# A change to a kernel

A Trainium2 kernel in raw Bass. Each change is traced through the code before it is run; then its result is given, and at the end why.

## The inputs

The reference program's inputs, by name, type and shape:

~~~text
x: float32 [3125, 256]
src: int32 [53125]
dst: int32 [53125]
edge_attr_128: float32 [53125, 128]
edge_weight: float32 [53125]
L0_gnn_Wn: float32 [256, 256]
L0_gnn_bn: float32 [256]
L0_gnn_We: float32 [256, 128]
L0_gnn_be: float32 [256]
L0_gnn_attn: float32 [1, 1, 256]
L0_ffn_Wg: float32 [256, 8]
L0_ffn_bg: float32 [8]
L0_ffn_W1: float32 [8, 256, 512]
L0_ffn_b1: float32 [8, 512]
L0_ffn_W2: float32 [8, 512, 256]
L0_ffn_b2: float32 [8, 256]
L1_gnn_W: float32 [256, 256]
L1_gnn_bias: float32 [256]
L1_gnn_gamma: float32 [256]
L1_gnn_beta: float32 [256]
L1_ffn_W_gat: float32 [256, 16]
L1_ffn_att_src: float32 [4, 4]
L1_ffn_att_dst: float32 [4, 4]
L1_ffn_b_gat: float32 [16]
L1_ffn_ln_gamma: float32 [16]
L1_ffn_ln_beta: float32 [16]
L1_ffn_W1: float32 [4, 256, 512]
L1_ffn_b1: float32 [4, 512]
L1_ffn_W2: float32 [4, 512, 256]
L1_ffn_b2: float32 [4, 256]
L1_ffn_edge_index: int32 [2, 32768]
~~~

## The kernel

This version passes the check below. Parts that the changes do not touch are left out, as marked.

~~~python
import itertools
import math
from contextlib import ExitStack
import concourse.bass as bass
import concourse.mybir as mybir
import numpy as np
F32, BF16, I32, U32 = mybir.dt.float32, mybir.dt.bfloat16, mybir.dt.int32, mybir.dt.uint32
ALU = mybir.AluOpType
ACT = mybir.ActivationFunctionType
AX = mybir.AxisListType
P = 128
N = 3125
# ... lines 13 to 21 left out
BG = 6
NCP = NC + BG
RING = 4
KB = -(-NC // BG) + 1
# ... lines 26 to 28 left out
BIG = 1.0e30
# ... lines 30 to 39 left out
GRING = 16
AHEAD = 6
SELF = 1 << 14
EBLOCKS = NC // BG + 1 + NT
ES = EBLOCKS * BG
# ... lines 45 to 50 left out
def emit_layernorm_project(nc, S, tag, w, n_out, keep_xT, sink, table=None, table_sb=None, before=None):
# ... lines 52 to 55 left out
    with ExitStack() as ctx:
        sb = lambda n, s, d: ctx.enter_context(nc.sbuf_tensor(tag + n, s, d))
# ... lines 58 to 66 left out
        def _(v):
            if before is not None:
                before(v)
            v.sem_inc(sunk, U)
            with v.Fori(0, OUT) as o:
# ... lines 72 to 90 left out
        def _(act):
            nc.scalar.preload_act_table(ACT.Sqrt)
            act.sem_inc(xt_ready, U)
            with act.Fori(0, OUT) as o:
# ... lines 95 to 97 left out
                for i in range(U):
                    act.wait_ge(transposed, (o + 1) * U + i + 1)
                    ins = nc.scalar.copy(xT[:, i, :], tp[:, i % SLOTS, 0:D])
                    if keep_xT:
                        ins = nc.scalar.copy(S.xnT[:, :, bass.ds(o * (U * P) + i * P, P)],
# ... lines 103 to 105 left out
        def _(pe):
            for each in (transposed, projected):
                pe.sem_inc(each, U)
            with pe.Fori(0, OUT) as o:
# ... lines 110 to 126 left out
        if table is not None:
            @block.sync
            def _(sp):
                rows = table.rearrange("(t p) d -> p t d", p=P)
                width = table.shape[1]
                with sp.Fori(0, OUT) as o:
# ... lines 133 to 136 left out
def emit_setup(nc, S, A):
# ... lines 138 to 141 left out
    with ExitStack() as ctx:
        sb = lambda n, s, d: ctx.enter_context(nc.sbuf_tensor("su_" + n, s, d))
# ... lines 144 to 148 left out
        be = sb("be", [P, KD], F32)
        dsti = sb("dsti", [P, NCP], I32)
        tilei = sb("tilei", [P, NCP], I32)
# ... lines 152 to 159 left out
        spj = sb("spj", [P, NC], I32)
# ... lines 161 to 164 left out
        def _(pool):
            nc.gpsimd.iota(S.iota[:], [[1, NP]], base=0, channel_multiplier=0,
                           allow_small_or_imprecise_dtypes=True).then_inc(made, 1)
            nc.gpsimd.iota(S.lane[:], [[1, 1]], base=0, channel_multiplier=1,
# ... lines 169 to 173 left out
        def _(sp):
            for dst, src in ((dsti[:], A["dst_pc"]), (S.src[:], A["src_pc"]), (spj[:], A["src_pj"]),
# ... lines 176 to 182 left out
                with nc.allow_non_contiguous_dma(reason="a few vectors, one element to a partition"):
# ... lines 184 to 188 left out
        def _(v):
            v.wait_ge(made, 2)
            nc.vector.tensor_scalar(S.ident[:], S.iota[:, 0:P], S.lane[:, 0:1], None, ALU.is_equal)
            nc.vector.tensor_scalar(S.identb[:], S.iota[:, 0:P], S.lane[:, 0:1], None, ALU.is_equal)
            nc.vector.tensor_scalar(S.tri[:], S.iota[:, 0:P], S.lane[:, 0:1], None, ALU.is_gt)
            nc.vector.tensor_copy(S.iotab[:], S.iota[:, 0:P])
# ... lines 195 to 197 left out
            nc.vector.tensor_scalar(S.countdown[:], S.iota[:, 0:NE0], -1.0, float(NE0), ALU.mult, ALU.add)
# ... lines 199 to 201 left out
            nc.vector.tensor_copy(S.dstf[:], dsti[:])
# ... lines 203 to 213 left out
            nc.vector.tensor_tensor(S.src_tile[:], S.srct[:, 0:NC].unsqueeze(2).to_broadcast([P, NC, NT]),
                                    S.iota[:, 0:NT].unsqueeze(1).to_broadcast([P, NC, NT]), ALU.is_equal)
# ... lines 216 to 226 left out
            nc.vector.tensor_scalar(key[:, 0, :], S.iota[:, 0:NC], 1.0, None, ALU.add)
            nc.vector.tensor_scalar(key[:, 1, :], S.iota[:, 0:NC], -1.0, float(NC), ALU.mult, ALU.add)
# ... lines 229 to 235 left out
            nc.vector.tensor_scalar(starts[:], S.iota[:, 0:KB], float(BG), None, ALU.mult)
            nc.vector.tensor_scalar(cnt[:, 1:2], ends[:, 1:2], -1.0, float(NC), ALU.mult, ALU.add)
            v.drain()
            nc.vector.tensor_scalar(cnt[:, 1:2], cnt[:, 1:2], float(NC - BG), None, ALU.min)
# ... lines 240 to 272 left out
def emit_edge_scores(nc, S, A, scatter, rec, rec_dram):
# ... lines 274 to 277 left out
    with ExitStack() as ctx:
        sb = lambda n, s, d: ctx.enter_context(nc.sbuf_tensor("es_" + n, s, d))
# ... lines 280 to 286 left out
        posi, lanei = sb("posi", [P, NC], I32), sb("lanei", [P, NC], I32)
# ... lines 288 to 296 left out
        GB = BG * P
# ... lines 298 to 300 left out
        def _(sp):
            sp.wait_ge(filled, 1)
            sp.dma_start(rec_dram.rearrange("(p c) r -> p c r", p=P), S.erec_sb[:]).then_inc(emptied, 16)
            with sp.Fori(0, NPIECE // 2) as o:
# ... lines 305 to 313 left out
        def _(pool):
# ... lines 315 to 317 left out
            issued = itertools.count()
# ... lines 319 to 325 left out
        def _(v):
# ... lines 327 to 336 left out
            v.sem_inc(read, 2)
            v.sem_inc(tile_read, 1)
# ... lines 339 to 344 left out
            nc.vector.tensor_scalar(starts[:], S.iota[:, 0:KB], float(GB), None, ALU.mult)
            nc.vector.tensor_tensor(tile_hot[:], S.srct[:, 0:NC].unsqueeze(1).to_broadcast([P, NT, NC]),
                                    S.iota[:, 0:NT].unsqueeze(2).to_broadcast([P, NT, NC]), ALU.is_equal)
            v.drain().then_inc(hots, 1)
            nc.vector.tensor_scalar(lanei[:], S.src[:, 0:NC], P - 1, None, ALU.bitwise_and)
            nc.vector.tensor_copy(rec[:, 1:NC + 1, 1], S.dstf[:, 0:NC])
# ... lines 351 to 372 left out
            with v.Fori(0, NPIECE // 2) as o:
                for i in range(2):
# ... lines 375 to 377 left out
                    rank_tile(o * 3 + i)
                    if i == 1:
                        rank_tile(o * 3 + 2)
                    v.wait_ge(mm, 2 * o + i + 1)
                    c = o * (2 * PIECE) + i * PIECE
                    nc.vector.tensor_tensor(
                        picked[:].rearrange("p (a c) t -> p a (c t)", a=2), ps[i][:, 0:2, 0:HALF * NT],
                        S.src_tile[:, bass.ds(c, PIECE), :].rearrange("p (a c) t -> p a (c t)", a=2), ALU.mult)
                    v.drain()
                    nc.vector.tensor_reduce(S.score[:, bass.ds(c, PIECE)], picked[:], AX.X, ALU.add)
                    v.drain()
                    nc.vector.tensor_tensor(S.score[:, bass.ds(c, PIECE)], S.score[:, bass.ds(c, PIECE)],
                                            ps[i][:, 2, 0:PIECE], ALU.add)
                    v.drain().then_inc(read, 1)
            with v.Fori(NT - 1, NT) as t:
                rank_tile(t)
            v.drain()
            nc.vector.tensor_copy(S.eranges[:], row[:])
            nc.vector.tensor_copy(posi[:], pos[:])
            v.drain()
            nc.vector.tensor_scalar(lanei[:], posi[:], P - 1, None, ALU.bitwise_and)
            v.drain()
            nc.vector.tensor_scalar(posi[:], posi[:], 7, None, ALU.logical_shift_right)
            nc.vector.tensor_copy(part[:], lanei[:])
            v.drain()
            nc.vector.tensor_copy(pos[:], posi[:])
            v.drain()
            nc.vector.scalar_tensor_tensor(part[:], part[:], float(ES), pos[:], ALU.mult, ALU.add)
            v.drain()
            nc.vector.tensor_copy(rec[:, 1:NC + 1, 0], part[:])
            nc.vector.memset(S.score[:, NC:NCP], 0.0)
            nc.vector.tensor_scalar(S.score[:, 0:NC], S.score[:, 0:NC], S.bias_attn[:, 0:1], None, ALU.add)
            v.drain()
            nc.vector.tensor_scalar(picked[:, 0:17, :].rearrange("p c t -> p (c t)")[:, 0:NC], S.score[:, 0:NC], 0.01, None, ALU.mult)
            v.drain()
            nc.vector.tensor_tensor(S.score[:, 0:NC], S.score[:, 0:NC],
                                    picked[:, 0:17, :].rearrange("p c t -> p (c t)")[:, 0:NC], ALU.max)
            v.drain()
        @block.tensor
        def _(pe):
            def rank_tile(t):
                pe.wait_ge(tile_read, t + 1)
                counts = tile_hot[:, bass.ds(t, 1), :].rearrange("p a c -> p (a c)")
                nc.tensor.matmul(psr[:, 0:NC], trib[:], counts, start=True, stop=True)
                nc.tensor.matmul(pst[:, 0:NC], onesb[:], counts, start=True, stop=True).then_inc(ranked, 1)
            pe.wait_ge(split, 1)
            pe.wait_ge(hots, 1)
            with pe.Fori(0, NPIECE // 2) as o:
                for i in range(2):
                    rank_tile(o * 3 + i)
                    pe.wait_ge(read, 2 * o + i + 1)
                    pe.wait_ge(arrived[i], 32 * o + 32)
                    for c in range(PIECE):
                        nc.tensor.matmul(ps[i][:, 2, c:c + 1], ea[:, i, c * P:(c + 1) * P], S.we_attn[:, 0:1],
                                         start=True, stop=True).then_inc(step, 1)
                    if i == 1:
                        rank_tile(o * 3 + 2)
                    pe.wait_ge(hot, 2 * o + i + 1)
                    for c in range(PIECE):
                        for k in range(3):
                            ins = nc.tensor.matmul(ps[i][:, c // HALF, (c % HALF) * NT:(c % HALF + 1) * NT],
                                                   onehot[:, i, c * P:(c + 1) * P], parts[:, k, :],
                                                   start=(k == 0), stop=(k == 2))
                        ins.then_inc(step if c < PIECE - 1 else mm, 1)
            with pe.Fori(NT - 1, NT) as t:
                rank_tile(t)
def tile_range(nc, eng, S, t):
    word = eng.value_load(S.ranges[0:1, bass.ds(t, 1)], min_val=2 * PACK, max_val=NT * KB * PACK)
    return eng.snap(word // PACK), eng.snap(word % PACK)
def chunk_of(nc, eng, g, g0, c0):
    return eng.snap(nc.s_assert_within(c0 + (g - g0) * BG, 0, NC, skip_runtime_bounds_check_because=
                                       "a tile's blocks end within a block of its last chunk"))
def slot_of(nc, eng, g, blocks, size):
    return eng.snap(nc.s_assert_within(g * size, 0, (blocks - 1) * size, skip_runtime_bounds_check_because=
                                       "whole blocks of all tiles are at most so many"))
def emit_aggregate(nc, S, tag, table, softmax):
    sem = S.sem
    gathered = [sem(f"{tag}_g{i}") for i in range(BG)]
    indexed, agg_done, masked, weighed = sem(tag + "_idx"), sem(tag + "_agg"), sem(tag + "_msk"), sem(tag + "_w")
    best, best_t, negs, negs_w, closed, evac = (sem(f"{tag}_{n}") for n in ("best", "bestT", "negs", "negsW", "closed", "evac"))
# ... lines 458 to 470 stand in the diff
        negm = sb("negm", [P, P], F32)
        rden = sb("rden", [P, 1], F32)
        relu = sb("relu", [P, D], F32)
        ps = ctx.enter_context(nc.psum_tensor(tag + "ps", [P, 2 * 512], F32))
        psT = ctx.enter_context(nc.psum_tensor(tag + "psT", [P, 512], F32))
        psM = ctx.enter_context(nc.psum_tensor(tag + "psM", [P, 512], F32))
        block = ctx.enter_context(nc.Block())
        source = S.src if softmax else S.esource
        class Tiles:
            def __init__(self, eng, who):
                self.eng = eng
                self.start, self.stop, self.first = (eng.alloc_register(f"{tag}_{who}_{n}") for n in ("start", "stop", "first"))
                eng.reg_mov(self.stop, 0)
            def load(self, t):
                if softmax:
                    self.next, self.next_first = tile_range(nc, self.eng, S, t)
                else:
                    self.next = self.eng.value_load(S.eranges[0:1, bass.ds(t + 1, 1)], min_val=0, max_val=EBLOCKS)
            def step(self):
                self.eng.reg_mov(self.start, self.stop)
                self.eng.reg_mov(self.stop, self.next)
                if softmax:
                    self.eng.reg_mov(self.first, self.next_first)
                    self.block, self.at = self.eng.snap(self.start), self.eng.snap(self.first)
            def blocks(self):
                return self.eng.Fori(self.start, self.stop)
            def first_block(self):
                return self.eng.Fori(self.block, self.block + 1)
            def other_blocks(self):
                return self.eng.Fori(self.block + 1, self.stop)
            def chunk(self, g):
                if softmax:
# ... lines 503 to 529 stand in the diff
            def find_max(t):
                pe.wait_ge(best, t + 1)
                nc.tensor.transpose(psT[:, 0:P], top1[:], S.ident[:]).then_inc(best_t, 1)
            def spread_max(t):
                pe.wait_ge(negs, t + 1)
                nc.tensor.matmul(psM[:, 0:P], S.ones[:, 0:P], diag[:], start=True, stop=True).then_inc(negs_w, 1)
            def open_tile(t):
                tiles.load(t)
                tiles.step()
                pe.wait_ge(evac, t + 1)
                nc.tensor.matmul(sum_of(t), S.zeros[0:1, 0:P], S.iota[0:1, 0:width], start=True, stop=False)
            def add_blocks(t, blocks):
                with blocks as g:
                    for i in range(BG):
                        pe.wait_ge(gathered[i], g * 16 + 16)
                        pe.wait_ge(weighed, (g + RING - 1) * BG + i + 2)
                        nc.tensor.matmul(sum_of(t), w[:, i, :], rows[:, i, 0:width],
                                         start=False, stop=False).then_inc(agg_done, 1)
            def close_tile(t):
                nc.tensor.matmul(sum_of(t), S.zeros[0:1, 0:P], S.iota[0:1, 0:width],
                                 start=False, stop=True).then_inc(closed, 1)
            if softmax:
                find_max(0)
                spread_max(0)
                with pe.Fori(0, NT - 1) as t:
                    find_max(t + 1)
                    open_tile(t)
                    add_blocks(t, tiles.first_block())
                    spread_max(t + 1)
                    add_blocks(t, tiles.other_blocks())
                    close_tile(t)
                open_tile(NT - 1)
                add_blocks(NT - 1, tiles.blocks())
                close_tile(NT - 1)
            else:
                with pe.Fori(0, NT) as t:
                    open_tile(t)
                    add_blocks(t, tiles.blocks())
                    close_tile(t)
        if not softmax:
            @block.vector
            def _(v):
                v.sem_inc(weighed, (RING - 1) * BG + 1)
                v.sem_inc(evac, 2)
                tiles = Tiles(v, "v")
                with v.Fori(0, NT) as t:
                    tiles.load(t)
                    tiles.step()
# ... lines 578 to 584 stand in the diff
                    nc.vector.tensor_tensor(S.agg[:, bass.ds(t * D, D)], ps[:, bass.ds(t % 2 * 512, D)], S.bias_row[:], ALU.add
                                            ).then_inc(evac, 1)
            @block.scalar
            def _(act):
# ... lines 589 to 594 stand in the diff
            v.sem_inc(evac, 2)
            ahead, middle, tiles = Tiles(v, "scan"), Tiles(v, "mid"), Tiles(v, "v")
            def pass_on():
                tiles.next, tiles.next_first = middle.stop, middle.first
# ... lines 599 to 607 stand in the diff
                nc.vector.memset(top[:], -BIG)
# ... lines 609 to 622 stand in the diff
                v.wait_ge(best_t, t + 1)
                nc.vector.tensor_reduce(m[:], psT[:, 0:P], AX.X, ALU.max)
                v.drain()
                nc.vector.tensor_scalar(m[:], m[:], -0.1 * BIG, -1.0, ALU.max, ALU.mult)
                v.drain()
                nc.vector.tensor_scalar(diag[:], S.ident[:], m[:, 0:1], None, ALU.mult).then_inc(negs, 1)
            def keep_max(t):
                v.wait_ge(negs_w, t + 1)
                nc.vector.tensor_copy(negm[:], psM[:, 0:P])
                v.drain()
# ... lines 633 to 640 stand in the diff
                                                   negm[:].unsqueeze(1).to_broadcast([P, BG, P]), ALU.mult, ALU.add
                                                   ).then_inc(masked, 1)
                    v.drain()
            def finish_tile(t, n):
                at = t % 2 * 512
                v.wait_ge(closed, n)
                nc.vector.tensor_scalar(rden[:], ps[:, bass.ds(at + D, 1)], 1e-16, None, ALU.add)
                v.drain()
                nc.vector.reciprocal(rden[:], rden[:])
                v.drain()
                nc.vector.tensor_scalar(relu[:], ps[:, bass.ds(at, D)], rden[:, 0:1], 0.0, ALU.mult, ALU.max).then_inc(evac, 1)
                v.drain()
                nc.vector.tensor_tensor(S.x[:, bass.ds(t * D, D)], S.x[:, bass.ds(t * D, D)], relu[:], ALU.add)
            scan(0)
            negate_max(0)
            middle.next, middle.next_first = ahead.stop, ahead.first
            middle.step()
            scan(1)
            pass_on()
            keep_max(0)
            mask_blocks(0, tiles.first_block())
            negate_max(1)
            mask_blocks(0, tiles.other_blocks())
            scan(2)
            with v.Fori(1, NT - 2) as t:
                pass_on()
                keep_max(t)
                mask_blocks(t, tiles.first_block())
                negate_max(t + 1)
                mask_blocks(t, tiles.other_blocks())
                finish_tile(t - 1, t)
                scan(t + 2)
            pass_on()
            keep_max(NT - 2)
            mask_blocks(NT - 2, tiles.first_block())
            negate_max(NT - 1)
            mask_blocks(NT - 2, tiles.other_blocks())
            finish_tile(NT - 3, NT - 2)
            pass_on()
            keep_max(NT - 1)
            mask_blocks(NT - 1, tiles.blocks())
            finish_tile(NT - 2, NT - 1)
            finish_tile(NT - 1, NT)
            v.drain()
        @block.scalar
        def _(act):
            nc.scalar.preload_act_table(ACT.Exp)
            act.sem_inc(weighed, (RING - 1) * BG + 1)
            tiles = Tiles(act, "act")
            with act.Fori(0, NT) as t:
                tiles.load(t)
                tiles.step()
                with tiles.blocks() as g:
                    c = tiles.chunk(g)
# ... lines 695 to 702 stand in the diff
        return
    if k < 2 * KH:
        pool.wait_ge(up_done, group * 2 * KH + k + 1)
    else:
        pool.wait_ge(down_done, U + group * U + k - 2 * KH + 1)
def emit_experts(nc, S, tag, A, n_experts, gate, beside=()):
    sem = S.sem
    PER = 2 * KH
    HALVES = ((0, 3), (3, U))
    W1, b1, W2, b2 = A[tag + "_W1"], A[tag + "_b1"], A[tag + "_W2"], A[tag + "_b2"]
    arrived1, arrived2, small, live1, live2 = (sem(f"{tag}_{n}") for n in ("w1", "w2", "small", "live1", "live2"))
    up_done, hid_ready, down_done, added = (sem(f"{tag}_{n}") for n in ("up", "hid", "down", "add"))
    with ExitStack() as ctx:
        sb = lambda n, s, d: ctx.enter_context(nc.sbuf_tensor(tag + n, s, d))
        w1, next1 = sb("w1", [P, KD, H0], F32), sb("w1n", [P, KD, H0], F32)
        w2, next2 = sb("w2", [P, KH, D], F32), sb("w2n", [P, KH, D], F32)
        bias1, bias_now = sb("b1", [P, n_experts, KH], F32), sb("b1now", [P, KH], F32)
        hid = [sb(f"hid{i}", [P, KH, (b - a) * P], F32) for i, (a, b) in enumerate(HALVES)]
        b2_rows = sb("b2", [P, n_experts, D], F32)
        up = [ctx.enter_context(nc.psum_tensor(f"{tag}up{i}", [P, 512], F32)) for i in range(2)]
        down = [ctx.enter_context(nc.psum_tensor(f"{tag}dn{i}", [P, 512], F32)) for i in range(U)]
        block = ctx.enter_context(nc.Block())
        def add_tiles(v, e, g):
            x_of = lambda j: S.x[:, bass.ds(g * (U * D) + j * D, D)]
            gate_of = lambda j: gate[:, bass.ds(g * U + j, 1), bass.ds(e, 1)].rearrange("p a b -> p (a b)")
            for j in range(U):
                nc.vector.scalar_tensor_tensor(x_of(j), b2_rows[:, bass.ds(e, 1), :].rearrange("p a d -> p (a d)"), gate_of(j),
                                               x_of(j), ALU.mult, ALU.add)
            v.drain()
            for j in range(U):
                v.wait_ge(down_done, U + (e * OUT + g) * U + j + 1)
                nc.vector.scalar_tensor_tensor(x_of(j), down[j][:, 0:D], gate_of(j), x_of(j), ALU.mult, ALU.add).then_inc(added, 1)
            v.drain()
        @block.sync
        def _(sp):
            def load(e):
                sp.dma_start(next1[:], W1[bass.ds(e, 1), :, :].rearrange("a (k p) h -> p (a k) h", p=P)).then_inc(arrived1, 16)
            def load2(e):
                sp.dma_start(next2[:], W2[bass.ds(e, 1), :, :].rearrange("a (k p) d -> p (a k) d", p=P)).then_inc(arrived2, 16)
            load(0)
            load2(0)
            with nc.allow_non_contiguous_dma(reason="biases, one element to a partition"):
                sp.dma_start(bias1[:], b1.rearrange("e (k p) -> p e k", p=P)).then_inc(small, 16)
            sp.dma_start(b2_rows[:], b2.unsqueeze(0).to_broadcast([P, n_experts, D])).then_inc(small, 16)
            with sp.Fori(1, n_experts) as e:
                sp.wait_ge(live1, e)
                load(e)
                sp.wait_ge(live2, e)
                load2(e)
            for scatter in beside:
                scatter.finish(sp)
        if beside:
            @block.gpsimd
            def _(pool):
                total = sum(scatter.last - scatter.first for scatter in beside)
                issued = itertools.count()
                def pace(pool):
                    wait_for_event(pool, next(issued) * n_experts * OUT * (PER + U) // total, up_done, down_done)
                for scatter in beside:
                    scatter.run(pool, pace)
        @block.tensor
        def _(pe):
            pe.sem_inc(down_done, U)
            with nc.Fori(0, n_experts, engines=[pe.engine], head_slot={pe.engine: 0}) as e:
                with pe.Fori(0, OUT) as g:
                    turn = e * OUT + g
                    pe.wait_ge(live1, e + 1)
                    for half, (a, b) in enumerate(HALVES):
                        size = (b - a) * P
                        for m in range(KH):
                            q = half * KH + m
                            pe.wait_ge(hid_ready, turn * PER + q + 1)
                            for k in range(KD):
                                ins = nc.tensor.matmul(up[q % 2][:, 0:size], w1[:, k, m * P:(m + 1) * P],
                                                       S.xnT[:, k, bass.ds(g * (U * P) + a * P, size)],
                                                       start=(k == 0), stop=(k == KD - 1))
                            ins.then_inc(up_done, 1)
                    pe.wait_ge(live2, e + 1)
                    for half, (a, b) in enumerate(HALVES):
                        pe.wait_ge(hid_ready, turn * PER + (half + 1) * KH + 2)
                        for j in range(a, b):
                            pe.wait_ge(added, turn * U + j + 1)
                            for k in range(KH):
                                ins = nc.tensor.matmul(down[j][:, 0:D], hid[half][:, k, (j - a) * P:(j - a + 1) * P],
# ... lines 787 to 789 left out
        def _(act):
            nc.scalar.preload_act_table(ACT.Gelu)
            act.sem_inc(hid_ready, 2)
            act.wait_ge(small, 32)
            with act.Fori(0, n_experts) as e:
                act.wait_ge(down_done, U + e * NT)
                act.wait_ge(arrived2, e * 16 + 16)
                nc.scalar.copy(w2[:], next2[:]).then_inc(live2, 1)
                nc.scalar.copy(bias_now[:].unsqueeze(1), bias1[:, bass.ds(e, 1), :])
                act.drain()
                with act.Fori(0, OUT) as g:
                    turn = e * OUT + g
                    for half, (a, b) in enumerate(HALVES):
                        act.wait_ge(down_done, turn * U + b)
                        for m in range(KH):
                            q = half * KH + m
                            act.wait_ge(up_done, turn * PER + q + 1)
                            nc.scalar.activation(hid[half][:, m, :], up[q % 2][:, 0:(b - a) * P], ACT.Gelu,
                                                 bias=bias_now[:, m:m + 1]).then_inc(hid_ready, 1)
        @block.vector
        def _(v):
# ... lines 811 to 814 left out
            v.sem_inc(added, U)
# ... lines 816 to 818 left out
            with v.Fori(0, n_experts - 1) as e:
                with v.Fori(0, OUT - 1) as g:
                    add_tiles(v, e, g)
                weights_over(e + 1)
                with v.Fori(OUT - 1, OUT) as g:
                    add_tiles(v, e, g)
            with v.Fori(n_experts - 1, n_experts) as e:
                with v.Fori(0, OUT) as g:
                    add_tiles(v, e, g)
def choose_two(nc, v, S, score, n, first, second, tmp, top):
    for r, pick in enumerate((first, second)):
        nc.vector.tensor_reduce(top[:, :, r], score[:], AX.X, ALU.max)
        v.drain()
        nc.vector.tensor_tensor(pick[:], score[:], top[:, :, r:r + 1].to_broadcast([P, NT, n]), ALU.is_equal)
# ... lines 833 to 839 left out
        if r == 0:
            nc.vector.scalar_tensor_tensor(score[:], pick[:], -BIG, score[:], ALU.mult, ALU.add)
            v.drain()
def emit_top2_mask(nc, S):
    with ExitStack() as ctx:
        sb = lambda n, s, d: ctx.enter_context(nc.sbuf_tensor("t2" + n, s, d))
        first, second = sb("a", [P, NT, NE0], F32), sb("b", [P, NT, NE0], F32)
        tmp, top = sb("c", [P, NT], F32), sb("d", [P, NT, 2], F32)
        block = ctx.enter_context(nc.Block())
        @block.vector
        def _(v):
            choose_two(nc, v, S, S.gate0, NE0, first, second, tmp, top)
# ... lines 852 to 859 left out
        sb = lambda n, s, d: ctx.enter_context(nc.sbuf_tensor("bn" + n, s, d))
# ... lines 861 to 909 left out
class Scatter:
    def __init__(self, nc, S, tag, rec, rec_dram, first, last, rec_sb=None):
# ... lines 912 to 915 left out
    def run(self, pool, pace):
        R = self.rec.shape[2]
        for c in range(self.first, self.last):
# ... lines 919 to 922 left out
            pool.indirect_dma_start(self.rec_dram, bass.IndirectOffsetOnAxis(ap=self.rec[:, c + 1, 0:1], axis=0),
# ... lines 924 to 931 left out
def emit_sort_edges(nc, S, A):
# ... lines 933 to 939 left out
    with ExitStack() as ctx:
        sb = lambda n, s, d: ctx.enter_context(nc.sbuf_tensor("so_" + n, s, d))
        srci, dsti, part_i = (sb(n, [P, GC], I32) for n in ("src", "dst", "parti"))
# ... lines 943 to 945 left out
        before = sb("before", [P, NT, GC + 1], F32)
# ... lines 947 to 982 left out
        def _(v):
# ... lines 984 to 997 left out
            nc.vector.tensor_tensor(hot_tile[:], tilef[:].unsqueeze(2).to_broadcast([P, GC, NT]),
                                    S.iota[:, 0:NT].unsqueeze(1).to_broadcast([P, GC, NT]), ALU.is_equal)
# ... lines 1000 to 1004 left out
            for b in range(GC // B1):
                if b >= 2:
                    v.wait_ge(counted, b - 1)
                nc.vector.tensor_tensor(hot_lane[:, b % 2, :, :],
                                        lanef[:, b * B1:(b + 1) * B1].unsqueeze(2).to_broadcast([P, B1, P]),
                                        S.iota[:, 0:P].unsqueeze(1).to_broadcast([P, B1, P]), ALU.is_equal).then_inc(lanes_hot, 1)
# ... lines 1011 to 1033 left out
            nc.vector.tensor_scalar(tile_sum[:], S.iota[:, 0:NT], float(P), S.lane[:, 0:1], ALU.mult, ALU.add)
            v.drain()
            nc.vector.tensor_scalar(tile_sum[:], tile_sum[:], float(SELF), None, ALU.add)
            nc.vector.tensor_scalar(base_t[:], S.iota[:, 0:NT], float(P), S.lane[:, 0:1], ALU.mult, ALU.add)
# ... lines 1038 to 1115 left out
        def _(act):
            nc.scalar.preload_act_table(ACT.Relu)
            for b in range(GC // B1):
                act.wait_ge(counted, b + 1)
                nc.scalar.copy(before[:, :, 1 + b * B1:1 + (b + 1) * B1],
# ... lines 1121 to 1127 left out
def emit_gate_and_experts(nc, S, A, out):
    sem = S.sem
    gathered = [sem(f"gt_g{i}") for i in range(GRING)]
# ... lines 1131 to 1136 left out
    J, H = GJ, HEADS
# ... lines 1138 to 1140 left out
    with ExitStack() as ctx:
        sb = lambda n, s, d: ctx.enter_context(nc.sbuf_tensor("gt_" + n, s, d))
        source, flag = sb("source", [P, J], I32), sb("flag", [P, J], I32)
# ... lines 1144 to 1182 left out
        def _(sp):
# ... lines 1184 to 1189 left out
            with nc.allow_non_contiguous_dma(reason="biases, one element to a partition"):
                sp.dma_start(bias1[:], b1.rearrange("e (k p) -> p e k", p=P)).then_inc(small, 16)
            sp.dma_start(b2_rows[:], b2.unsqueeze(0).to_broadcast([P, NE1, D])).then_inc(small, 16)
            with sp.Fori(1, NE1) as e:
# ... lines 1194 to 1211 left out
        def _(pool):
            pool.wait_ge(unpacked, 1)
            for j in range(J):
                turn, lane = divmod(j, GRING)
                if turn:
                    pool.wait_ge(gathered[lane], 16 * turn)
                wait_for_event(pool, j * NE1 * OUT * (PER + U) // J, up_done, down_done)
                pool.indirect_dma_start(land[:, j, :], None, S.table_gat,
                                        bass.IndirectOffsetOnAxis(ap=source[:, j:j + 1], axis=0)).then_inc(gathered[lane], 16)
            pool.wait_ge(saved, 16)
            for t in range(NT):
# ... lines 1223 to 1225 left out
                pool.indirect_dma_start(sums[:, t, :], None, S.gstate,
                                        bass.IndirectOffsetOnAxis(ap=S.gend[:, t:t + 1], axis=0)).then_inc(drawn[lane], 16)
        @block.vector
        def _(v):
# ... lines 1230 to 1241 left out
            nc.vector.tensor_scalar(source[:], S.rec_sb[:, :, 0], SELF - 1, None, ALU.bitwise_and)
# ... lines 1243 to 1253 left out
            v.sem_inc(taken, U)
# ... lines 1255 to 1257 left out
            with v.Fori(0, NE1 - 1) as e:
                with v.Fori(0, OUT - 1) as g:
                    take_tiles(e, g)
                weights_over(e + 1)
                with v.Fori(OUT - 1, OUT) as g:
# ... lines 1263 to 1273 left out
            nc.vector.tensor_scalar(away, start, -BIG, None, ALU.mult)
            v.drain()
            nc.vector.tensor_tensor_scan(reach, keep, zero, 1.0, ALU.mult, ALU.add)
            for i in range(GRING):
                v.wait_ge(gathered[i], 16 * ((J - i + GRING - 1) // GRING))
# ... lines 1279 to 1293 left out
            for h in range(H):
                nc.vector.tensor_tensor_scan(best[:, h, :], away, logits[:, h, :], -BIG, ALU.add, ALU.max)
            nc.vector.tensor_scalar(mass[:, 0, :], reach, -1.0, BIG, ALU.add, ALU.mult)
# ... lines 1297 to 1299 left out
            carry_over(1, H, ALU.add, ALU.max, -BIG)
# ... lines 1301 to 1382 left out
            for g in range(OUT):
# ... lines 1384 to 1389 left out
                v.sem_inc(tiled, 1)
        @block.scalar
        def _(act):
            nc.scalar.preload_act_table(ACT.Gelu)
            act.sem_inc(hid_ready, 2)
            act.wait_ge(small, 32)
            with act.Fori(0, NE1) as e:
                act.wait_ge(down_done, U + e * NT)
                act.wait_ge(arrived2, e * 16 + 16)
                nc.scalar.copy(w2, next2).then_inc(live2, 1)
                nc.scalar.copy(bias_now[:].unsqueeze(1), bias1[:, bass.ds(e, 1), :])
                act.drain()
                with act.Fori(0, OUT) as g:
                    turn = e * OUT + g
                    for half, (a, b) in enumerate(HALVES):
                        act.wait_ge(down_done, turn * U + b)
                        for m in range(KH):
                            q = half * KH + m
                            act.wait_ge(up_done, turn * PER + q + 1)
                            nc.scalar.activation(hid[half][:, m, :], up[q % 2][:, 0:(b - a) * P], ACT.Gelu,
# ... lines 1410 to 1419 left out
        def _(pe):
            pe.sem_inc(down_done, U)
            with nc.Fori(0, NE1, engines=[pe.engine], head_slot={pe.engine: 0}) as e:
                with pe.Fori(0, OUT) as g:
                    turn = e * OUT + g
                    pe.wait_ge(live1, e + 1)
                    for half, (a, b) in enumerate(HALVES):
                        size = (b - a) * P
                        for m in range(KH):
                            q = half * KH + m
# ... lines 1430 to 1436 left out
                    for half, (a, b) in enumerate(HALVES):
                        pe.wait_ge(hid_ready, turn * PER + (half + 1) * KH + 2)
                        for j in range(a, b):
                            pe.wait_ge(taken, turn * U + j + 1)
                            for k in range(KH):
                                ins = nc.tensor.matmul(down[j][:, 0:D], hid[half][:, k, (j - a) * P:(j - a + 1) * P],
# ... lines 1443 to 1452 left out
def build_kernel(nc, A, out):
    with ExitStack() as ctx:
        S = _Shared()
# ... lines 1456 to 1463 left out
        S.sem = sem
        def sb(n, s, d, c=ctx):
            return c.enter_context(nc.sbuf_tensor("k_" + n, s, d))
        def dram(n, s, d):
            return nc.dram_tensor(n, s, d, kind="Internal").ap()
        S.x = sb("x", [P, NT * D], F32)
        S.lane = sb("lane", [P, 1], F32)
        S.ident, S.tri, S.zeros, S.ones = (sb(n, [P, P], F32) for n in ("ident", "tri", "zeros", "ones"))
        S.identb, S.iotab = sb("identb", [P, P], BF16), sb("iotab", [P, P], BF16)
        S.countdown = sb("countdown", [P, NE0], F32)
        S.gend = sb("gend", [P, NT], I32)
        S.rec_sb = sb("rec", [P, GJ, 1], I32)
        S.gate0, S.gate1 = sb("gate0", [P, NT, NE0], F32), sb("gate1", [P, NT, NE1], F32)
        edges = ctx.enter_context(ExitStack())
        sb_edges = lambda n, s, d: sb(n, s, d, edges)
        S.iota = sb_edges("iota", [P, NP], F32)
        S.src = sb_edges("src", [P, NCP], I32)
        S.dstf, S.ew, S.score, S.srct = (sb_edges(n, [P, NCP], F32) for n in ("dstf", "ew", "score", "srct"))
        S.ranges = sb_edges("ranges", [P, NT], I32)
        S.erec_sb = sb_edges("erec", [P, ES, 3], I32)
        S.esource, S.elane, S.eweight = (sb_edges(n, [P, ES], d) for n, d in (("esource", I32), ("elane", F32), ("eweight", F32)))
        S.eranges = sb_edges("eranges", [P, NT + 1], I32)
        S.lane_row = dram("lane_row", [NC * P], BF16)
        recg = sb_edges("recg", [P, GREC + 1, 2], I32)
        S.recg = recg
        rec_dram = dram("records", [P * GREC, 1], I32)
        S.glane_row, S.gtile_row = dram("glane_row", [GE], BF16), dram("gtile_row", [GE], BF16)
        S.gstate = dram("gstate", [GSLOTS, GROW], F32)
        rece = sb_edges("rece", [P, NC + 1, 4], I32)
        erec_dram = dram("erecords", [P * ES, 3], I32)
        table = dram("table", [NP, TW], F32)
        S.table_gat = dram("table_gat", [NP, GROW], F32)
# ... lines 1496 to 1636 left out
~~~

## The check

Each version is built for the chip and then run in the instruction-level simulator with its race detector on. The run must end, and the outputs must be finite and agree with the reference within bounds. A version can fail by a data race, a semaphore race, a deadlock, NaN or inf, wrong values, a read of memory that it has not written, or a refusal by the build. The simulator fills memory that was never written with NaN and refuses most reads of bytes that still belong to an earlier tile.

## Change 1, to the kernel above

~~~diff
--- before.py
+++ after.py
@@ -458,13 +458,13 @@
     width = D + 1 if softmax else D
     with ExitStack() as ctx:
         sb = lambda n, s, d: ctx.enter_context(nc.sbuf_tensor(tag + n, s, d))
-        idx = sb("idx", [P, BG], I32)
+        idx = sb("idx", [P, 2 * BG], I32)
         rows = sb("rows", [P, BG, TW], F32)
         w = sb("w", [P, BG, P], F32)
         nb = sb("nb", [P, RING, BG, P], F32)
         ne = sb("ne", [P, BG, P], F32)
         mb = sb("mb", [P, BG, P], F32)
-        top = sb("top", [P, BG // 2, P], F32)
+        top = sb("top", [P, BG, P], F32)
         top1 = sb("top1", [P, P], F32)
         m = sb("m", [P, 1], F32)
         diag = sb("diag", [P, P], F32)
@@ -503,27 +503,39 @@
                     return chunk_of(nc, self.eng, g, self.block, self.at)
                 return slot_of(nc, self.eng, g, EBLOCKS, BG)
         def put_indices(act, g, c):
-            for i in range(BG):
-                act.wait_ge(agg_done, g * BG + i + 1)
-                nc.scalar.copy(idx[:, i:i + 1], source[:, bass.ds(c + i, 1)]).then_inc(indexed, 1)
+            act.wait_ge(agg_done, g * BG + 1)
+            nc.scalar.copy(idx[:, bass.ds(g % 2 * BG, BG)], source[:, bass.ds(c, BG)]).then_inc(indexed, 1)
         @block.gpsimd
         def _(pool):
             if softmax:
                 total = tile_range(nc, pool, S, NT - 1)[0]
             else:
                 total = pool.value_load(S.eranges[0:1, NT:NT + 1], min_val=1, max_val=EBLOCKS)
-            count = pool.alloc_register(tag + "_count")
-            pool.reg_mov(count, 0)
-            with pool.Fori(0, total) as g:
+            pairs = pool.snap((pool.snap(total) + 1) // 2)
+            count, block_count = pool.alloc_register(tag + "_count"), pool.alloc_register(tag + "_blocks")
+            pool.reg_mov(count, 1)
+            pool.reg_mov(block_count, 0)
+            def gather_block(half):
+                pool.reg_add(block_count, block_count, 1)
+                pool.wait_ge(indexed, 1)
+                pool.wait_ge(indexed, block_count)
                 for i in range(BG):
                     pool.reg_add(count, count, 1)
-                    pool.wait_ge(indexed, 1)
-                    pool.wait_ge(indexed, count)
+                    pool.wait_ge(agg_done, 1)
+                    pool.wait_ge(agg_done, count)
                     pool.indirect_dma_start(rows[:, i, 0:TW], None, table,
-                                            bass.IndirectOffsetOnAxis(ap=idx[:, i:i + 1], axis=0)).then_inc(gathered[i], 16)
+                                            bass.IndirectOffsetOnAxis(ap=idx[:, half * BG + i:half * BG + i + 1], axis=0)
+                                            ).then_inc(gathered[i], 16)
+            with pool.Fori(0, pairs):
+                for half in range(2):
+                    gather_block(half)
+            landed = pool.snap(pairs * 32)
+            for i in range(BG):
+                pool.wait_ge(gathered[i], 16)
+                pool.wait_ge(gathered[i], landed)
         @block.tensor
         def _(pe):
-            pe.sem_inc(agg_done, BG)
+            pe.sem_inc(agg_done, BG + 1)
             tiles = Tiles(pe, "pe")
             def sum_of(t):
                 return ps[:, bass.ds(t % 2 * 512, width)]
@@ -578,7 +590,7 @@
                     with tiles.blocks() as g:
                         c = tiles.chunk(g)
                         for i in range(BG):
-                            v.wait_ge(agg_done, g * BG + i + 1)
+                            v.wait_ge(agg_done, g * BG + i + 2)
                             nc.vector.tensor_scalar(w[:, i, :], S.iota[:, 0:P], S.elane[:, bass.ds(c + i, 1)],
                                                     S.eweight[:, bass.ds(c + i, 1)], ALU.is_equal, ALU.mult).then_inc(weighed, 1)
                     v.wait_ge(closed, t + 1)
@@ -589,6 +601,7 @@
                 total = act.value_load(S.eranges[0:1, NT:NT + 1], min_val=1, max_val=EBLOCKS)
                 with act.Fori(0, total) as g:
                     put_indices(act, g, slot_of(nc, act, g, EBLOCKS, BG))
+                act.drain().then_inc(indexed, 1)
             return
         @block.vector
         def _(v):
@@ -599,9 +612,9 @@
                 tiles.step()
                 middle.next, middle.next_first = ahead.stop, ahead.first
                 middle.step()
-            def mask(to, t, c, i):
-                nc.vector.tensor_scalar(to[:, i, :], S.iota[:, bass.ds(t * P, P)], S.dstf[:, bass.ds(c + i, 1)], -BIG,
-                                        ALU.not_equal, ALU.mult)
+            def others(to, t, c):
+                nc.vector.tensor_tensor(to[:], S.iota[:, bass.ds(t * P, P)].unsqueeze(1).to_broadcast([P, BG, P]),
+                                        S.dstf[:, bass.ds(c, BG)].unsqueeze(2).to_broadcast([P, BG, P]), ALU.not_equal)
             def scan(t):
                 ahead.load(t)
                 ahead.step()
@@ -609,14 +622,12 @@
                 v.drain()
                 with ahead.blocks() as g:
                     c = ahead.chunk(g)
-                    for i in range(BG):
-                        mask(mb, t, c, i)
+                    others(mb, t, c)
                     v.drain()
-                    for i in range(BG):
-                        if i == BG // 2:
-                            v.drain()
-                        nc.vector.scalar_tensor_tensor(top[:, i % (BG // 2), :], mb[:, i, :], S.score[:, bass.ds(c + i, 1)],
-                                                       top[:, i % (BG // 2), :], ALU.add, ALU.max)
+                    nc.vector.scalar_tensor_tensor(mb[:], mb[:], -BIG, S.score[:, bass.ds(c, BG)].unsqueeze(2).to_broadcast([P, BG, P]),
+                                                   ALU.mult, ALU.add)
+                    v.drain()
+                    nc.vector.tensor_tensor(top[:], top[:], mb[:], ALU.max)
                     v.drain()
                 nc.vector.tensor_reduce(top1[:], top[:].rearrange("p i n -> p n i"), AX.X, ALU.max).then_inc(best, 1)
             def negate_max(t):
@@ -633,8 +644,7 @@
             def mask_blocks(t, blocks):
                 with blocks as g:
                     c = tiles.chunk(g)
-                    nc.vector.tensor_tensor(ne[:], S.iota[:, bass.ds(t * P, P)].unsqueeze(1).to_broadcast([P, BG, P]),
-                                            S.dstf[:, bass.ds(c, BG)].unsqueeze(2).to_broadcast([P, BG, P]), ALU.not_equal)
+                    others(ne, t, c)
                     v.drain()
                     v.wait_ge(weighed, g * BG + 1)
                     nc.vector.scalar_tensor_tensor(nb[:, bass.ds(g % RING, 1), :, :].rearrange("p a i n -> p (a i) n"), ne[:], -BIG,
@@ -695,8 +705,9 @@
                     put_indices(act, g, c)
                     act.wait_ge(masked, g + 1)
                     for i in range(BG):
-                        act.wait_ge(agg_done, g * BG + i + 1)
+                        act.wait_ge(agg_done, g * BG + i + 2)
                         nc.scalar.activation(w[:, i, :], nb[:, bass.ds(g % RING, 1), i, :].rearrange("p a n -> p (a n)"), ACT.Exp, bias=S.score[:, bass.ds(c + i, 1)]).then_inc(weighed, 1)
+            act.drain().then_inc(indexed, 1)
 def wait_for_event(pool, event, up_done, down_done):
     group, k = divmod(event - AHEAD, 2 * KH + U)
     if group < 0:
~~~

### Trace

1. Hunks in order.
 - Hunk 1: `idx` grows from [P, BG] to [P, 2 * BG]; `top` grows from BG // 2 to BG planes.
 - Hunk 2: `put_indices` becomes one wait and one copy per block into half `g % 2`. Pool runs pairs of blocks, waits on `indexed` per block and on `agg_done` per chunk, then waits for `gathered`. PE starts `agg_done` at BG + 1.
 - Hunk 3: the non-softmax vector wait on `agg_done` goes from +1 to +2.
 - Hunk 4: a drain with an increment of `indexed` follows the ACT loop (non-softmax).
 - Hunk 5: `mask` becomes `others`, one block-wide comparison.
 - Hunk 6: `scan` becomes three block-wide instructions on `mb` and `top`.
 - Hunk 7: `mask_blocks` calls `others`.
 - Hunk 8: the softmax ACT wait goes to +2, and a drain with an increment of `indexed` follows.

2. Space. `idx` gains 6·4 = 24 bytes per partition and `top` gains 3·128·4 = 1536. Many allocations are left out, so no total can be formed; the growth is small.

3. Can ACT overwrite an `idx` half that a gather still reads? `agg_done` starts at 7. `act.wait_ge(agg_done, g * BG + 1)` means matmuls done ≥ 6g + 1 − 7 = 6(g − 1).
 - g = 0 needs 1 and g = 1 needs 7; both are met at the start, and the two halves are distinct and unused.
 - g = 2 needs 13, so 6 matmuls: all of block 0, whose half it reuses.
 - g = 50 needs 301, so 294 matmuls: blocks 0 to 48.
 Each of those matmuls follows `pe.wait_ge(gathered[i], g * 16 + 16)`, so the gather that read the half has fully landed. The Trainium skill's DMA page says that a full increment of 16 means all data landed. The half is free.

4. Can a gather overwrite `rows[:, i]` while a matmul reads it? This order used to come through ACT's per-chunk wait, which is gone; Pool now has its own. `count` starts at 1 and is raised first, so block b, chunk i waits for 1 + 6b + i + 1 = 6b + i + 2. Subtracting 7 leaves 6(b − 1) + i + 1 matmuls, which includes block b − 1, chunk i.
 - b = 0, i = 0..5: 2..7, all met by the initial 7.
 - b = 1, i = 0: 8, the first matmul done.
 - b = 1, i = 5: 13, the sixth.
 That is the exact bound needed, no looser.

5. Are the indices there when Pool gathers? `block_count` is raised to b + 1 before `pool.wait_ge(indexed, block_count)`, and ACT raises `indexed` once per block, by the copy itself. `half` 0 is even b and `half` 1 is odd b, as the body takes two blocks a trip; ACT writes at `g % 2 * BG`. The columns `half * BG + i` match.

6. What does the rounding up do? `pairs` = (total + 1) // 2. With total = 134, 67 pairs are 134 blocks and the extra `indexed` increment has no waiter. With total = 135, 68 pairs make 136 blocks, one more than ACT feeds.
 - That block, b = 135, waits for `indexed` ≥ 136: 135 copies plus `act.drain().then_inc(indexed, 1)` give 136.
 - Its chunk 5 waits for 6·135 + 7 = 817; the final `agg_done` is 7 + 810 = 817. Met exactly, with no hang.
 - It reads half 1, which holds block 133's indices, written and valid, so the table accesses stay in bounds. Only total = 1 would leave half 1 unwritten. The softmax range has a stated minimum of 2; the other loop has 25 tiles of edges (N = 3125, P = 128), so its real total is well above 1, although its `min_val` is 1.
 - It overwrites `rows` after the last matmul that reads them, by step 4's count, and no later matmul reads the result.

7. Could that last gather land after the buffers are given up? `landed` = pairs · 32. Each pair adds 2·16 to every `gathered[i]`, so 68 pairs give 2176, and Pool waits for that in all six semaphores. The tail is held.

8. Semaphore races. Is more than one DMA in flight on one `gathered[i]`? The gather of block b on lane i waits for matmul (b − 1, i), which waited for 16·b, so the earlier DMA was complete. The extra block obeys the same wait. The DMA page's warning about two DMAs sharing a semaphore is thus not met. `indexed` is raised only by ACT, whose queue the PSUM page calls strict FIFO, and the last raise is on a drain, which waits for the engine to go idle. `agg_done` is raised only by PE: first the sequencer increment, then matmuls, which complete in program order.

9. `w` reuse. Vector (non-softmax) and ACT (softmax) wait for 6g + i + 2, less 7: matmul (g − 1, i) done. The offset moved together with the initial value. For g = 0, i = 5 it needs 7, met. No other printed wait on `agg_done` remains with the old offset.

10. Deadlock. ACT's wait in `put_indices` for block g now needs only blocks up to g − 2, weaker than before. Pool's wait for block b needs matmuls of block b − 1, which need gathers of b − 1 and `weighed`, all earlier work. Nothing later is waited on, including across `find_max` and `spread_max`, whose order is unchanged. The `nb` ring still relies on `weighed` ≥ 6g + 1 with a start of 19: blocks up to g − 4 done. No cycle appears.

11. `scan`. `others` gives 1 where the destination differs. Then `mb * -BIG + score`, then a max with `top`. A match yields the score, a mismatch about −1e30, as the old mask plus score did. All planes are reduced by `top[:].rearrange("p i n -> p n i")`. The Vector page warns that the DRAIN after each instruction does not make a same-engine read safe; here `v.drain()` stands after `others`, after the in-place scale-and-add, and after the max, and the context `v.drain()` follows `memset(top)`. The in-place operands coincide exactly. Hence each read has its fence.

12. Operands. `others` takes two SBUF fp32 operands with all partitions from 0, so the quadrant rule is respected; the same broadcast form stood in `mask_blocks`. The score broadcast is a third operand like `negm`'s. Slices reach c + 6 ≤ NC + 6 = NCP, and `S.score[:, NC:NCP]` is memset. The `source` copy covers the columns previously copied singly. For the other table, g·6 ≤ ES − 6. Names `others`, `gather_block` and `landed` are defined before use, with drains after the loops, not inside.

13. Registers. `snap` wraps `pairs` and `landed`; `block_count` is used in a wait as `count` already was. Division by 2 resembles `word // PACK`. How the builder lowers it is not shown, a small residue.

14. Weighing. No fault was found. The riskiest access is the padded odd block's gather, which reads stale `idx` and rewrites `rows`; `pool.wait_ge(agg_done, count)` with the drain's increment and the `landed` wait closes it. The forecast is that the check is passed.

Verdict before the run: it passes the check (chance of passing: 88 in 100).

### Result

The version passed the check. It also gave the right result on a Trainium2 chip.

## Why change 1 passed

A near version failed with a semaphore race:

~~~text
SemaphoreRace: Activation (I-5525) increments semaphore 160:a0_idx from 77 to 78 and is not ordered after Pool (I-4403)'s wait for it >= 77, which can be met by Activation (I-5405) (incremented it to 77) and also by this update: on hardware the wait may pass after either.
~~~

From that version to this one:

~~~diff
--- before.py
+++ after.py
@@ -602,5 +602,5 @@
                 with act.Fori(0, total) as g:
                     put_indices(act, g, slot_of(nc, act, g, EBLOCKS, BG))
-                act.sem_inc(indexed, 1)
+                act.drain().then_inc(indexed, 1)
             return
         @block.vector
@@ -708,5 +708,5 @@
                         act.wait_ge(agg_done, g * BG + i + 2)
                         nc.scalar.activation(w[:, i, :], nb[:, bass.ds(g % RING, 1), i, :].rearrange("p a n -> p (a n)"), ACT.Exp, bias=S.score[:, bass.ds(c + i, 1)]).then_inc(weighed, 1)
-            act.sem_inc(indexed, 1)
+            act.drain().then_inc(indexed, 1)
 def wait_for_event(pool, event, up_done, down_done):
     group, k = divmod(event - AHEAD, 2 * KH + U)
~~~

The change most easily breaks at the padded block of an odd total. Pool runs `pairs` times two blocks, so it may wait for one more `indexed` count than `put_indices` supplies, and ACT must add that count after its loop.

The passing version adds it with `act.drain().then_inc(indexed, 1)`. The near version used `act.sem_inc(indexed, 1)`. Its message says that Activation's increment from 77 to 78 is not ordered after Pool's wait for at least 77, which the increment to 77 can meet and so can this update. Likely the first is the last block's copy and the second the added `sem_inc`; the message does not name the instructions' lines, but the diff alters only these increments.

The PSUM page states the rule: a semaphore increment executed by the sequencer waits only for prior instructions to be dispatched, while a drain waits for the engine to go idle. So the early count could stand in for the copy's, and Pool could gather with indices not yet written. With the drain, the added count follows the copy's own increment.

The rest holds by counting: `count` starts at 1 against PE's BG + 1 = 7, so a gather waits for the matmul that read its `rows` chunk, and `landed` keeps Pool until the last gathers finish.

The trace in hindsight. The forecast was right. Step 8 decided it: the last raise of `indexed` "is on a drain, which waits for the engine to go idle", which is what the near version lacked. Steps 4, 6 and 7 closed the padded block's slots, counts and end. The recounted values in steps 3, 4, 6 and 7 agree with the code. Step 6 rests partly on a guess that the non-softmax total is well above 1, and step 13 leaves the register lowering open; the pass settles both for the inputs run. Step 5's test on `indexed` is sound only with step 8, since it counts the copies alone.

To carry over. When a loop is padded to an even trip count and the producer adds one closing increment, check that this increment is ordered after the increment of the last real write, as on a drain, or after the wait that counts that write.
